# A change to a kernel

A Trainium2 kernel in raw Bass. Each change is traced through the code before it is run; then its result is given, and at the end why.

## The inputs

The reference program's inputs, by name, type and shape:

~~~text
x: float32 [16, 56, 128]
ctx_1024: float32 [16, 1500, 128]
L0_attn_Wqk_t: float32 [128, 128]
L0_attn_Wv_t: float32 [128, 128]
L0_attn_Wo_t: float32 [128, 128]
L0_attn_tau_t: float32 [16, 1, 1]
L0_attn_Wqk_c: float32 [128, 128]
L0_attn_Wv_c: float32 [128, 128]
L0_attn_Wo_c: float32 [128, 128]
L0_attn_tau_c: float32 [8, 1, 1]
L0_attn_ln1_w: float32 [128]
L0_attn_ln1_b: float32 [128]
L0_attn_ln2_w: float32 [128]
L0_attn_ln2_b: float32 [128]
L0_attn_gamma1: float32 [128]
L0_attn_gamma2: float32 [128]
L0_xattn_wq: float32 [128, 128]
L0_xattn_bq: float32 [128]
L0_xattn_wk: float32 [128, 128]
L0_xattn_bk: float32 [128]
L0_xattn_wv: float32 [128, 128]
L0_xattn_bv: float32 [128]
L0_xattn_wo: float32 [128, 128]
L0_xattn_bo: float32 [128]
L0_ffn_gate_w: float32 [8, 128]
L0_ffn_wg: float32 [8, 512, 128]
L0_ffn_wu: float32 [8, 512, 128]
L0_ffn_wd: float32 [8, 128, 512]
~~~

## The kernel

This version passes the check below. Parts that the changes do not touch are left out, as marked.

~~~python
from contextlib import ExitStack
import numpy as np
import concourse.bass as bass
from concourse import mybir
F32 = mybir.dt.float32
F32R = mybir.dt.float32r
ALU = mybir.AluOpType
ACT = mybir.ActivationFunctionType
AX = mybir.AxisListType
B, N, D, S = 16, 56, 128, 1500
H, DH = 16, 8
CH, CD = 8, 16
E, I = 8, 512
EPS = 1e-5
PAIRS = B // 2
PITCH = 64
HQ = H * N
HALF = HQ // 2
KT, KR = 12, S // 12
KC = 3
KW = S // KC
QT7 = HQ // 128
IT = I // 128
TT = B * N // 128
GH = 4
GROUPS = H // GH
SHIFT_ROW = 3 * GH * DH
# ... lines 28 to 33 left out
        self.engine, self.sem, self.n = engine, sem, 0
# ... lines 35 to 40 left out
        self.engine = engine
        return self
def shape_constants():
# ... lines 44 to 57 stand in the diff
        at[name] = (n, a.shape[1])
        lots.append(a.astype(np.float32))
        n += a.shape[1]
    return np.concatenate(lots, axis=1), at
def build(nc, x_in, ctx_in, mats_in, rows_in, cols_in, gate_in, consts_in, const_at, wgu_in, wd_in, out):
    ctx = ExitStack()
    with ctx:
        def sb(name, shape, dt=F32):
            return ctx.enter_context(nc.sbuf_tensor(name, shape, dt))
        def sem(name):
            return ctx.enter_context(nc.semaphore(name))
        PS = ctx.enter_context(nc.psum_tensor("PS", [128, 8, 512], F32))
        X = sb("X", [128, PAIRS, D])
        mats = sb("mats", [128, len(MATS), D])
        rows = sb("rows", [128, len(ROWS), D])
        cols = sb("cols", [128, len(COLS)])
        gate = sb("gate", [128, E])
# ... lines 75 to 78 left out
        C = {n: consts[:, a:a + w] for n, (a, w) in const_at.items()}
# ... lines 80 to 107 left out
        def layernorm_power(pool, number):
            pool.wait_ge(moments_ready, number + 1)
            nc.gpsimd.tensor_scalar(rstd[:, :], moments[:, :, 1], EPS, None, ALU.add).then_inc(eps_added, 1)
# ... lines 111 to 118 left out
                body(n, n % 2, n // 2)
        def exists(n, count):
# ... lines 121 to 132 stand in the diff
        k_projected = sem("k_projected")
        k_ready = sem("k_ready")
        k_lo_ready = sem("k_lo_ready")
# ... lines 136 to 143 stand in the diff
        def load_ctx(sp, b, j):
            sp.dma_start(ctxT[:, j, :], ctx_in[bass.ds(b, 1), :, :].rearrange("a p k -> p (a k)")
                         ).then_inc(ctx_loaded[j], 16)
        def project_keys(pe, b, j, u, c):
            if c == 0:
                pe.wait_ge(ctx_loaded[j], 16 * (u + 1))
            nc.tensor.matmul(MISC[:, 0:KW], MAT["wk"], ctxT[:, j, KW * c:KW * c + KW], start=True, stop=True
                             ).then_inc(k_projected, 1)
        def project_values(pe, b, j, u, c, bank=MISC):
# ... lines 153 to 159 left out
        def first_keys(pe, b):
            for c in range(KC):
                if c > 0:
                    pe.wait_ge(k_ready, KC * b + c)
                project_keys(pe, b, b, 0, c)
        def read_keys(act, b, j, u, c):
            if c == 0:
                if later(b, 2):
                    act.wait_ge(stack_loaded[j], 16 * STACK_DMAS * u)
                    act.wait_ge(max_scored, QT7 * KC * (b - 1))
            if later(b, 1):
                act.wait_ge(k_lo_ready, KC * (b - 1) + c + 1)
            act.wait_ge(k_projected, KC * b + c + 1)
# ... lines 173 to 176 left out
        def lower_keys(pool, b, j, u):
            if later(b, 2):
                pool.wait_ge(stack_loaded[j], 16 * STACK_DMAS * u)
            for c in range(KC):
                pool.wait_ge(k_ready, KC * b + c + 1)
# ... lines 182 to 184 left out
        def read_values(dve, b, j, c, bank=MISC):
            dve.wait_ge(v_projected, KC * b + c + 1)
            if c == 0 and later(b, 2):
                dve.wait_ge(pv_done, KT * (b - 1))
            nc.vector.tensor_tensor(
# ... lines 190 to 192 left out
                .broadcast_to([KR, 4, H // 2, 2 * DH]), ALU.add).then_inc(v_ready, 1)
# ... lines 194 to 196 left out
        with s1:
# ... lines 198 to 247 left out
            out1_added = sem("out1_added")
# ... lines 249 to 272 left out
            with nc.Block() as block:
                @block.sync
                def _(sp):
                    sp.dma_start(X[:, :, :], x_in).then_inc(x_loaded, 16)
                    sp.dma_start(consts[:, :], consts_in).then_inc(consts_loaded, 16)
                    sp.dma_start(cols[:, :], cols_in).then_inc(consts_loaded, 16)
                    sp.dma_start(rows[:, :, :], rows_in).then_inc(consts_loaded, 16)
                    sp.dma_start(mats[:, :, :], mats_in).then_inc(weights_loaded, 16)
                    sp.dma_start(gate[:, :], gate_in).then_inc(weights_loaded, 16)
# ... lines 282 to 284 left out
                def _(pool):
# ... lines 286 to 290 left out
                    def blocks(p, j):
                        if later(p, 2):
                            pool.wait_ge(logits_done, p - 1)
                        if later(p, 1):
# ... lines 295 to 302 left out
                    def turn(p, j, u):
                        if exists(p + 3, PAIRS):
                            blocks(p + 3, 1 - j)
# ... lines 306 to 312 stand in the diff
                def _(act):
                    act.wait_ge(consts_loaded, 48)
# ... lines 315 to 318 left out
                    for c in range(2):
                        act.wait_ge(qk_projected, c + 1)
                        nc.scalar.copy(qkT[:, c * 512:(c + 1) * 512], PS[:, 2 + c, :]).then_inc(qk_read, 1)
                    act.wait_ge(qk_read, 2)
                    def copy_qk(p, j):
                        if later(p, 2):
                            act.wait_ge(logits_done, p - 1)
                        nc.scalar.copy(qk_pair[:, j, :], qkT[:, bass.ts(p, 128)]).then_inc(qk_copied, 1)
                    def copy_v(p, j):
                        nc.scalar.copy(v_pair[:, j, :, :], v_all[:, bass.ts(p, 2), :]).then_inc(v_copied, 1)
# ... lines 329 to 372 left out
                    for c in range(2):
                        act.wait_ge(vc_projected, c + 1)
                        nc.scalar.copy(qkT[:, c * 512:(c + 1) * 512], PS[:, 6 + c, :]).then_inc(vc_ready, 1)
# ... lines 376 to 387 left out
                def _(dve):
# ... lines 389 to 413 left out
                    def shift(p, j):
                        dve.wait_ge(logits_done, p + 1)
                        for a in range(2):
                            last = nc.vector.tensor_reduce(out=row_max[:, j, 8 * a:8 * a + 8], in_=logit_half(j, a),
                                                           axis=AX.X, op=ALU.max)
                        last.then_inc(max_done, 1)
                        dve.wait_ge(max_done, p + 1)
                        if later(p, 2):
                            dve.wait_ge(turned, 4 * (p - 1))
                        for a in range(2):
                            last = nc.vector.tensor_tensor(
                                by_head(probs[:, j, a * HALF:(a + 1) * HALF]), logit_half(j, a),
                                row_max[:, j, 8 * a:8 * a + 8].unsqueeze(2).broadcast_to([128, 8, N]), ALU.subtract)
                        last.then_inc(shifted_ready, 1)
                    def normalise(p, j):
                        dve.wait_ge(exp_ready, p + 1)
                        tile = by_head(probs[:, j, :])
                        nc.vector.tensor_reduce(out=row_sum[:, j, :], in_=tile, axis=AX.X, op=ALU.add).then_inc(sum_done, 1)
                        dve.wait_ge(sum_done, p + 1)
                        nc.vector.reciprocal(row_sum[:, j, :], row_sum[:, j, :]).then_inc(inverse_done, 1)
# ... lines 434 to 442 stand in the diff
                        if p == 1:
                            dve.wait_ge(weights_loaded, 32)
# ... lines 445 to 447 left out
                            for k in range(4):
                                last = nc.vector.tensor_scalar(wo_quarter[:, k, :], wo_scaled[:, 0, :],
                                                               C["quarter"][:, k:k + 1], None, ALU.mult)
# ... lines 451 to 453 left out
                    def add_heads(p):
                        dve.wait_ge(out1_done, p + 1)
                        nc.vector.tensor_tensor(Z[:, bass.ds(p, 1), :], Z[:, bass.ds(p, 1), :], OUT1.unsqueeze(1), ALU.add
                                                ).then_inc(out1_added, 1)
                    def turn(p, j, u):
                        if exists(p + 1, PAIRS):
                            shift(p + 1, 1 - j)
                        if exists(p + 3, PAIRS):
                            blocks(p + 3, 1 - j)
                        if later(p, 1):
                            add_heads(p - 1)
                        if exists(p + 1, PAIRS):
# ... lines 466 to 472 stand in the diff
                    step.mark(nc.vector.memset(gram_left[PITCH // 2:PITCH, :, :], 0.0))
                    step.wait()
                    for c in range(4):
                        dve.wait_ge(qkc_projected, c + 1)
                        for side, r in ((gram_right, PITCH), (gram_left, N)):
# ... lines 478 to 480 left out
                    mask = C["block"].unsqueeze(1).broadcast_to([128, 8, D])
                    for c in range(2):
                        part = gram[:, 8 * c:8 * c + 8, :]
                        dve.wait_ge(gram_done, c + 1)
                        step.mark(nc.vector.scalar_tensor_tensor(
                            part, PS[:, 2 * c:2 * c + 2, :].rearrange("p a (b d) -> p (a b) d", b=4), coef[:, 2:3], mask,
                            ALU.mult, ALU.add))
                        step.wait()
                        nc.vector.tensor_reduce(out=gmin[:, 8 * c:8 * c + 8], in_=part, axis=AX.X, op=ALU.min
                                                ).then_inc(gram_shift, 1)
                    for c in range(2):
                        part, total = gram[:, 8 * c:8 * c + 8, :], gsum[:, 8 * c:8 * c + 8]
# ... lines 493 to 508 left out
                def _(pe):
# ... lines 510 to 513 left out
                                last = nc.tensor.transpose(PS[:, c, 128 * p:128 * p + 128], Y[:, 4 * c + p, :], C["ident"])
# ... lines 515 to 545 left out
                    def turn_probs(p, j, a):
                        for h in range(8):
                            last = nc.tensor.transpose(PS[0:N, 4 + h // 4, 128 * (h % 4):128 * (h % 4) + 128],
                                                       probs[:, j, (8 * a + h) * N:(8 * a + h + 1) * N], C["ident"])
                            if h % 4 == 3:
                                last.then_inc(turned, 1)
                    def attend(p, j):
# ... lines 553 to 555 left out
                        for e in range(2):
                            for k in range(4):
                                last = nc.tensor.matmul(
                                    PS[32 * k:32 * k + 32, 6, 256 * e:256 * e + 256], v_pair[:, j, e, 32 * k:32 * k + 32],
                                    probsT[:, j, 4 * k:4 * k + 4, PITCH * e:PITCH * e + PITCH], start=True, stop=True)
# ... lines 561 to 567 stand in the diff
                            for e in range(2):
                                last = nc.tensor.matmul(PS[PITCH * e:PITCH * e + PITCH, 7, 0:D],
                                                        heads_out[:, j, e, PITCH * k:PITCH * k + PITCH], wo_quarter[:, k, :],
# ... lines 571 to 579 left out
                    def turn(p, j, u):
                        if later(p, 1):
                            project_heads(p - 1, 1 - j)
                        turn_probs(p, j, 0)
                        if exists(p + 2, PAIRS):
                            logit_products(p + 2, j, 0)
                        pe.wait_ge(turned_copied[0], p + 1)
                        if exists(p + 2, PAIRS):
                            logit_squares(p + 2, j, 0)
                        turn_probs(p, j, 1)
                        if exists(p + 2, PAIRS):
                            logit_products(p + 2, j, 1)
                        attend(p, j)
                        if exists(p + 2, PAIRS):
# ... lines 594 to 600 stand in the diff
                    for b in range(B):
                        twice = T2[:, b, :, :].rearrange("p a n -> p (a n)")
                        mm = nc.tensor.matmul(PS[:, 2 + b // 4, 128 * (b % 4):128 * (b % 4) + 128], twice, MAT["Wqk_c"],
# ... lines 604 to 606 left out
                    pe.wait_ge(k_ready, KC)
# ... lines 608 to 610 left out
                    for b in range(B):
# ... lines 612 to 614 left out
                        r = slice(0, PITCH + N)
# ... lines 616 to 630 left out
                    for c in range(2):
                        for p in range(4 * c, 4 * c + 4):
                            for e in range(2):
                                last = nc.tensor.matmul(
                                    PS[PITCH * e:PITCH * e + PITCH, 4 + c, 128 * (p % 4):128 * (p % 4) + 128],
                                    qkT[:, 128 * p + PITCH * e:128 * p + PITCH * e + PITCH], gram[:, 2 * p + e, :],
# ... lines 637 to 640 left out
        w_gate_up = sb("w_gate_up", [128, 2, 2 * I])
        w_down = sb("w_down", [128, 2, IT, D])
        gate_up_loaded = [sem("gate_up_loaded_0"), sem("gate_up_loaded_1")]
        down_loaded = [sem("down_loaded_0"), sem("down_loaded_1")]
        def load_gate_up(sp, e, j):
            sp.dma_start(w_gate_up[:, j, :], wgu_in[bass.ds(e, 1), :, :].rearrange("a p n -> p (a n)")
                         ).then_inc(gate_up_loaded[j], 16)
        def load_down(sp, e, j):
            sp.dma_start(w_down[:, j, :, :], wd_in[bass.ds(e, 1), :, :, :].rearrange("a p t n -> p (a t) n")
                         ).then_inc(down_loaded[j], 16)
        s2 = ExitStack()
        def sb2(name, shape, dt=F32):
# ... lines 653 to 663 stand in the diff
                return 4 + (j + n) % 2 if later(b, 1) else (n + 4) % 6
            def max_chunks(t):
                before = sum(map(sum, MAX_PLACES[EARLY:t])) if t >= EARLY else AHEAD + sum(map(sum, MAX_PLACES[:t]))
                out = []
                for count in MAX_PLACES[t]:
                    out.append(range(before, before + count))
                    before += count
# ... lines 671 to 677 stand in the diff
            q_lo = sb2("q_lo", [128, B * PITCH], F32R)
            k_stack = sb2("k_stack", [SHIFT_ROW + 1, 2, GROUPS, S], F32R)
            q_block_hi = sb2("q_block_hi", [128, 2, HQ], F32R)
            q_block_lo = sb2("q_block_lo", [128, 2, HQ], F32R)
            q_stack = sb2("q_stack", [128, 2, HQ], F32R)
# ... lines 683 to 688 stand in the diff
            y2_turned = sem("y2_turned")
            y2_copied = sem("y2_copied")
            q_projected = sem("q_projected")
            q_split = sem("q_split")
# ... lines 693 to 700 stand in the diff
            p_ready = sem("p_ready")
            o_copied = sem("o_copied")
            den_done = sem("den_done")
            den_inverted = sem("den_inverted")
            o_scaled = sem("o_scaled")
# ... lines 706 to 711 stand in the diff
                    def load_stack(b, j):
                        if isinstance(b, int) and b < 2:
                            sp.wait_ge(k_lo_ready, KC * (b + 1))
                        else:
                            sp.wait_ge(s_done, KT * (b - 1))
                        for q, part in enumerate((k_hi, k_lo, k_hi)):
# ... lines 718 to 729 stand in the diff
                            sp.wait_ge(v_projected, KC * (b + 1))
# ... lines 731 to 736 stand in the diff
                        load_down(sp, e, e)
                @block.gpsimd
                def _(pool):
# ... lines 740 to 742 left out
                    def blocks(b, j):
                        for part, dst in ((q_hi, q_block_hi), (q_lo, q_block_lo)):
                            q = part[:, :].bitcast(F32).rearrange("p (b n) -> p b n", n=PITCH)[:, bass.ds(b, 1), 0:N]
                            nc.gpsimd.tensor_tensor(dst[:, j, :].rearrange("p (h n) -> p h n", h=H),
                                                    q.broadcast_to([128, H, N]),
                                                    C["head"].unsqueeze(2).broadcast_to([128, H, N]), ALU.mult
                                                    ).then_inc(q_blocks, 1)
                    pool.wait_ge(q_split, 1)
                    blocks(0, 0)
                    blocks(1, 1)
# ... lines 753 to 759 stand in the diff
                @block.scalar
                def _(act):
                    for c in range(KC):
                        read_keys(act, 1, 1, 0, c)
# ... lines 764 to 774 stand in the diff
                            act.wait_ge(pv_done, KT * b + t - RING + 1)
                        nc.scalar.activation(P[:, t % RING, :].rearrange("p (a n) -> p a n", a=2),
                                             PS[0:KR, 2 * (t % 2):2 * (t % 2) + 2, 0:HALF], ACT.Exp).then_inc(p_ready, 1)
                    def copy_sums(b):
                        act.wait_ge(pv_done, KT * (b + 1))
# ... lines 780 to 793 stand in the diff
                    copy_sums(B - 1)
                @block.vector
                def _(dve):
                    step = steps_of["dve"].again(dve)
                    layernorm(dve, step, 3, X, Y2, y2_ready)
                    dve.wait_ge(y2_ready, 2)
                    nc.vector.tensor_tensor(X[:, :, :], X[:, :, :], ROW["bo"].unsqueeze(1).broadcast_to([128, PAIRS, D]),
                                            ALU.add).then_inc(o_scaled, 1)
                    projected = PS[:, 2:4, :].rearrange("p a n -> p (a n)")
                    for c, part in enumerate((slice(0, 2 * PITCH), slice(2 * PITCH, B * PITCH))):
                        dve.wait_ge(q_projected, c + 1)
                        step.mark(nc.vector.tensor_scalar(q_all[:, part], projected[:, part], COL["bq"], DH ** -0.5,
                                                          ALU.add, ALU.mult))
                        step.wait()
                        step.mark(nc.vector.tensor_copy(q_hi[:, part], q_all[:, part]))
                        step.wait()
                        nc.vector.tensor_tensor(q_lo[:, part], q_all[:, part], q_hi[:, part].bitcast(F32), ALU.subtract
                                                ).then_inc(q_split, 1)
                    def take_max(b, j, n):
                        dve.wait_ge(max_scored, QT7 * KC * b + n + 1)
                        nc.vector.tensor_reduce(out=chunk_max[:, n // KC, n % KC:n % KC + 1],
                                                in_=PS[:, max_bank(b, j, n), 0:KW], axis=AX.X, op=ALU.max
                                                ).then_inc(max_taken, 1)
                    def join_max(b, a):
# ... lines 818 to 826 stand in the diff
                            for a in range(2):
                                if n == HALF_TILES[a].stop * KC - 1:
                                    join_max(b, a)
# ... lines 830 to 836 stand in the diff
                                                ).then_inc(o_scaled, 1)
                    def residual(b, j, u):
# ... lines 839 to 845 stand in the diff
                        for t in range(KT):
                            first, second, third = max_chunks(t)
                            mb, mj = max_batch(b, j, t)
                            if exists(mb, B):
                                take_chunks(mb, mj, first)
                            if exists(b + 1, B) and t in VALUE_SLOTS:
                                read_values(dve, b + 1, 1 - j, VALUE_SLOTS.index(t))
                            if later(b, 1):
                                if DEN_SLOT <= t < DEN_SLOT + 2:
                                    invert(b - 1, t - DEN_SLOT)
                                if t == DEN_SLOT + 2:
                                    scale_heads(b - 1)
                                if t == OUT_SLOT:
                                    residual(b - 1, 1 - j, u if j == 1 else u - 1)
                            if exists(mb, B):
# ... lines 861 to 868 left out
                def _(pe):
                    pe.wait_ge(v_ready, KC)
# ... lines 871 to 874 left out
                            last = nc.tensor.transpose(PS[:, c, 128 * p:128 * p + 128], Y2[:, 4 * c + p, :], C["ident"])
# ... lines 876 to 880 left out
                    released = [None]
                    def shared_bank(after):
                        if released[0]:
                            pe.wait_ge(*released[0])
                        released[0] = after
                    def max_scores(b, j, n):
                        if n == 0:
                            pe.wait_ge(q_blocks, 2 * b + 1)
                            pe.wait_ge(k_ready, KC * (b + 1))
                        if later(b, 1):
                            pe.wait_ge(max_taken, QT7 * KC * b + n - 1)
                        elif n == 4:
                            pe.wait_ge(q_split, 2)
                        elif n >= 6:
                            pe.wait_ge(max_taken, n - 5)
# ... lines 896 to 919 stand in the diff
                            pe.wait_ge(k_lo_ready, KC * (b + 3))
                        for g in range(GROUPS):
                            o = g % 2 * GH * N
                            last = nc.tensor.matmul(PS[0:KR, 2 * (t % 2) + g // 2, o:o + GH * N],
                                                    k_stack[:, j, g, KR * t:KR * t + KR],
                                                    q_stack[0:SHIFT_ROW + 1, j, g * GH * N:(g + 1) * GH * N],
                                                    start=True, stop=True)
                        last.then_inc(s_done, 1)
                    def weigh(b, j, t):
# ... lines 929 to 935 stand in the diff
                                g = 4 * r + k
                                last = nc.tensor.matmul(PS[32 * k:32 * k + 32, 6, 2 * N * r:2 * N * r + 2 * N],
                                                        values[:, j, t, g, :], P[:, t % RING, 2 * N * g:2 * N * g + 2 * N],
                                                        start=(t == 0 and r == 0), stop=(t == KT - 1),
                                                        skip_group_check=True)
# ... lines 941 to 967 stand in the diff
                            scores(b, j, u, t)
                            if exists(mb, B):
                                for n in first:
                                    max_scores(mb, mj, n)
                            if exists(b + 2, B) and t in KEY_SLOTS:
                                c = KEY_SLOTS.index(t)
                                shared_bank((k_ready, KC * (b + 2) + c + 1))
                                project_keys(pe, b + 2, j, u + 1, c)
                            if exists(b + 1, B) and t in VALUE_SLOTS:
                                c = VALUE_SLOTS.index(t)
                                shared_bank((v_ready, KC * (b + 1) + c + 1))
                                project_values(pe, b + 1, 1 - j, u if j == 0 else u + 1, c)
                            if later(b, 1):
                                if t == DEN_SLOT:
# ... lines 982 to 989 stand in the diff
                            if t in WEIGH_SLOTS:
                                q = WEIGH_SLOTS.index(t) - 1
                                for w in range(QUAD):
                                    if q >= 0:
                                        weigh(b, j, QUAD * q + w)
                                    elif later(b, 1):
                                        weigh(b - 1, 1 - j, KT - QUAD + w)
                            if exists(mb, B):
# ... lines 998 to 1000 left out
                    for w in range(QUAD):
                        weigh(B - 1, 1, KT - QUAD + w)
# ... lines 1003 to 1007 left out
        with s3:
# ... lines 1009 to 1048 left out
            for b in range(B):
                n = 0
                while n < N:
                    tile, row = divmod(N * b + n, 128)
# ... lines 1053 to 1061 left out
            with nc.Block() as block:
                @block.sync
                def _(sp):
                    sp.wait_ge(y3_ready, 2)
                    for b, n, tile, row, size in moves:
                        r0 = PITCH * (b % 2) + n
                        sp.dma_start(X3[row:row + size, tile, :], X[r0:r0 + size, b // 2, :]).then_inc(moved, 16)
                    def period(e, j, u):
                        if not isinstance(e, int) or e + 1 < E:
                            if later(e, 1):
                                sp.wait_ge(y3_ready, 2)
                                sp.wait_ge(w_split, e)
                                load_gate_up(sp, e + 1, 1 - j)
                                sp.wait_ge(y3_ready, 2)
                                sp.wait_ge(down_done, 2 * e)
                                load_down(sp, e + 1, 1 - j)
                    experts(sp, period)
                    sp.wait_ge(summed, FREE_BANKS + 2 * E)
                    sp.dma_start(out, X3[:, :, :]).then_inc(stored, 16)
                    sp.wait_ge(stored, 16)
# ... lines 1082 to 1094 left out
                def _(act):
                    def round_weights(e, j, u):
# ... lines 1097 to 1099 left out
                        nc.scalar.copy(w_hi[:, j, :], w_gate_up[:, j, :]).then_inc(w_rounded, 1)
                    act.wait_ge(x2_ready, B)
                    round_weights(0, 0, 0)
                    for c in range(2):
                        act.wait_ge(y3_turned, c + 1)
                        rows_, part = slice(c * HALF, (c + 1) * HALF), PS[:, c, :].rearrange("p (b n) -> p b n", n=PITCH)
# ... lines 1106 to 1122 left out
                def _(dve):
                    step = steps_of["dve"].again(dve)
                    dve.wait_ge(x2_ready, B)
                    layernorm(dve, step, 4, X, Y3, y3_ready)
                    dve.wait_ge(y3_copied, 2)
                    for c in range(2):
                        part = slice(c * HALF, (c + 1) * HALF)
# ... lines 1130 to 1172 left out
                    def add_outputs(e, j, half):
# ... lines 1174 to 1178 left out
                        dve.wait_ge(down_done, 2 * e + half + 1)
                        dve.wait_ge(summed, FREE_BANKS + 2 * e + half - 1)
# ... lines 1181 to 1201 left out
                def _(pe):
# ... lines 1203 to 1205 left out
                            last = nc.tensor.transpose(PS[:, c, 128 * p:128 * p + 128], Y3[:, 4 * c + p, :], C["ident"])
# ... lines 1207 to 1228 left out
                    def period(e, j, u):
                        down_turn[0] = u if j == 1 else u - 1
                        pe.wait_ge(w_split, e + 1)
                        for k in range(UNITS):
# ... lines 1233 to 1235 left out
                            for side, done in ((0, gate_done), (1, up_done)):
                                w = slice(I * side + 128 * t, I * side + 128 * t + 128)
                                bank = PS[:, 2 * side + k % 2, 0:HALF]
                                hi, lo = (part[:, c * HALF:(c + 1) * HALF] for part in (T_hi, T_lo))
                                nc.tensor.matmul(bank, w_hi[:, j, w], hi, start=True, stop=False)
                                nc.tensor.matmul(bank, w_hi[:, j, w], lo, start=False, stop=False)
                                nc.tensor.matmul(bank, w_lo[:, j, w], hi, start=False, stop=True).then_inc(done, 1)
# ... lines 1243 to 1284 left out
~~~

## The check

Each version is built for the chip and then run in the instruction-level simulator with its race detector on. The run must end, and the outputs must be finite and agree with the reference within bounds. A version can fail by a data race, a semaphore race, a deadlock, NaN or inf, wrong values, a read of memory that it has not written, or a refusal by the build. The simulator fills memory that was never written with NaN and refuses most reads of bytes that still belong to an earlier tile.

## Change 1, to the kernel above

~~~diff
--- before.py
+++ after.py
@@ -44,14 +44,11 @@
     row = np.arange(128)
     ident = np.eye(128)
     head = (row[:, None] // DH == np.arange(H)[None, :]) * 1.0
-    sel = np.zeros((2, 128, 128))
-    for q, part in enumerate((0, 0, 1)):
-        sel[part, row, 32 * q + row % 32] = 1.0
     den = (row[:, None] == 32 * (row[None, :] // 32) + 16) * 1.0
     quarter = (row[:, None] // DH % 4 == np.arange(4)[None, :]) * 1.0
     block = np.where(row[:, None] // CD == row[None, :] // CD, 0.0, OFF_BLOCK)
     before = np.broadcast_to((np.arange(E)[None, :] < np.arange(E)[:, None]) * 1.0, (128, E, E)).reshape(128, -1)
-    parts = {"ident": ident, "neg_ident": -ident, "sel_hi": sel[0], "sel_lo": sel[1], "den": den, "block": block,
+    parts = {"ident": ident, "den": den, "block": block,
              "ones": np.ones((128, 128)), "head": head, "quarter": quarter, "before": before}
     at, lots, n = {}, [], 0
     for name, a in parts.items():
@@ -121,12 +118,11 @@
             return not isinstance(n, int) or n < count
         def later(n, first):
             return not isinstance(n, int) or n >= first
-        sel = sb("sel", [128, 3, 128], F32R)
         ctxT = sb("ctxT", [128, 2, S])
         k_full = sb("k_full", [128, S])
         k_hi = sb("k_hi", [128, 2, S], F32R)
         k_lo = sb("k_lo", [128, 2, S], F32R)
-        max_col = sb("max_col", [128, QT7, 128], F32R)
+        max_turn = sb("max_turn", [128, 2, 128])
         values = sb("values", [KR, 2, KT, H // 2, 32])
         ctx_loaded = [sem("ctx_loaded_0"), sem("ctx_loaded_1")]
         stack_loaded = [sem("stack_loaded_0"), sem("stack_loaded_1")]
@@ -136,8 +132,8 @@
         v_projected = sem("v_projected")
         v_ready = sem("v_ready")
         max_scored = sem("max_scored")
+        STACK_DMAS = 2 * 3 * GROUPS
         pv_done = sem("pv_done")
-        sel_ready = sem("sel_ready")
         cleared = sem("cleared")
         MISC = PS[:, 7, :]
         SPARE = PS[:, 6, :]
@@ -306,7 +302,7 @@
                     pipelined(pool, turn, PAIRS)
                     nc.gpsimd.memset(gram_left[:, :, :], -0.5).then_inc(left_filled, 1)
                     layernorm_power(pool, 2)
-                    nc.gpsimd.memset(max_col[:, :, :].bitcast(F32), 0.0)
+                    nc.gpsimd.memset(max_turn[:, :, :], 0.0)
                     lower_keys(pool, 0, 0, 0)
                     nc.gpsimd.memset(values[:, :, :, :, :], 1.0).then_inc(cleared, 1)
                 @block.scalar
@@ -434,9 +430,6 @@
                         dve.wait_ge(inverse_done, p + 1)
                         nc.vector.tensor_tensor(tile, tile, row_sum[:, j, :].unsqueeze(2).broadcast_to([128, H, N]),
                                                 ALU.mult).then_inc(probs_ready, 1)
-                    nc.vector.tensor_copy(sel[:, 0, :], C["sel_hi"]).then_inc(out1_added, 1)
-                    nc.vector.tensor_copy(sel[:, 1, :], C["sel_lo"])
-                    nc.vector.tensor_copy(sel[:, 2, :], C["neg_ident"]).then_inc(sel_ready, 1)
                     dve.wait_ge(scaled_ready, 1)
                     for p in range(3):
                         blocks(p, p % 2)
@@ -466,7 +459,7 @@
                             normalise(p + 1, 1 - j)
                     pipelined(dve, turn, PAIRS)
                     add_heads(PAIRS - 1)
-                    dve.wait_ge(out1_added, PAIRS + 1)
+                    dve.wait_ge(out1_added, PAIRS)
                     layernorm(dve, step, 2, Z, Y, y_ready)
                     step.mark(nc.vector.tensor_tensor(X[:, :, :], X[:, :, :], Z[:, :, :], ALU.add))
                     dve.wait_ge(left_filled, 1)
@@ -561,7 +554,8 @@
                         last.then_inc(pv1_done, 1)
                     def project_heads(p, j):
                         pe.wait_ge(pv1_copied, p + 1)
-                        pe.wait_ge(out1_added, p + 1)
+                        if later(p, 1):
+                            pe.wait_ge(out1_added, p)
                         if not isinstance(p, int) or p + 1 < PAIRS:
                             pe.wait_ge(probs_ready, p + 2)
                         for k in range(4):
@@ -594,7 +588,7 @@
                             logit_squares(p + 2, j, 1)
                     pipelined(pe, turn, PAIRS)
                     project_heads(PAIRS - 1, 1)
-                    pe.wait_ge(out1_added, PAIRS + 1)
+                    pe.wait_ge(out1_added, PAIRS)
                     first_keys(pe, 0)
                     turn_tokens(1)
                     pe.wait_ge(y_copied, 4)
@@ -653,11 +647,12 @@
             return s2.enter_context(nc.sbuf_tensor(name, shape, dt))
         with s2:
             EARLY = 10
-            MAX_PLACES = [(1, 1, 0), (1, 1, 1), (1, 0, 0), (1, 1, 0), (1, 0, 0), (1, 1, 1),
-                          (1, 0, 0), (1, 1, 0), (1, 1, 0), (1, 1, 0), (0, 1, 0), (1, 0, 0)]
-            KEY_SLOTS, VALUE_SLOTS, STACK_SLOTS, DEN_SLOT, OUT_SLOT = [0, 1, 3], [2, 4, 5], [8, 10], 6, 11
+            MAX_PLACES = [(1, 1, 0), (1, 1, 1), (1, 0, 0), (1, 0, 0), (1, 0, 0), (1, 1, 1),
+                          (1, 0, 0), (1, 1, 0), (1, 1, 0), (1, 0, 0), (1, 1, 0), (1, 1, 0)]
+            KEY_SLOTS, VALUE_SLOTS, TURN_SLOTS, DEN_SLOT, OUT_SLOT = [0, 3, 7], [2, 4, 6], [8, 10], 2, 4
             RING, QUAD, WEIGH_SLOTS = 6, 4, [1, 5, 9]
             HALF_TILES = [slice(0, -(-HALF // 128)), slice(-(-HALF // 128), QT7)]
+            HALF_ROWS = HALF_TILES[0].stop
             assert sum(map(sum, MAX_PLACES)) == QT7 * KC
             AHEAD = sum(map(sum, MAX_PLACES[EARLY:]))
             def max_bank(b, j, n):
@@ -671,7 +666,6 @@
                 return out
             def max_batch(b, j, t):
                 return (b + 2, j) if t >= EARLY else (b + 1, 1 - j)
-            STACK_DMAS = 3 * GROUPS
             q_all = sb2("q_all", [128, B * PITCH])
             Y2 = q_all[:, :].rearrange("p (a d) -> p a d", a=PAIRS)
             q_hi = sb2("q_hi", [128, B * PITCH], F32R)
@@ -683,6 +677,7 @@
             chunk_max = sb2("chunk_max", [128, QT7, KC])
             P = sb2("P", [KR, RING, HQ])
             ones_row = P[:, :, :].rearrange("p a n -> p (a n)")[0:1, 0:S]
+            neg_rows = sb2("neg_rows", [HALF_ROWS, 2, 2, 128], F32R)
             heads_sum = sb2("heads_sum", [128, 4 * N])
             heads_out2 = sb2("heads_out2", [128, 4 * N])
             y2_ready = sem("y2_ready")
@@ -693,8 +688,9 @@
             ones_ready = sem("ones_ready")
             ones_loaded = sem("ones_loaded")
             q_blocks = sem("q_blocks")
-            q_selected = sem("q_selected")
-            q_stacked = sem("q_stacked")
+            max_turned = sem("max_turned")
+            rows_ready = sem("rows_ready")
+            shift_loaded = [sem("shift_loaded_0"), sem("shift_loaded_1")]
             max_taken = sem("max_taken")
             max_ready = sem("max_ready")
             s_done = sem("s_done")
@@ -706,6 +702,7 @@
             out_done = sem("out_done")
             x2_ready = sem("x2_ready")
             OSUM = PS[:, 6, 0:4 * N]
+            OUT2 = PS[:, 6, 4 * N:4 * N + D]
             with nc.Block() as block:
                 @block.sync
                 def _(sp):
@@ -718,12 +715,28 @@
                             for g in range(GROUPS):
                                 sp.dma_start(k_stack[32 * q:32 * q + 32, j, g, :].bitcast(F32),
                                              part[32 * g:32 * g + 32, j, :].bitcast(F32)).then_inc(stack_loaded[j], 16)
+                    def load_queries(b, j):
+                        sp.wait_ge(q_blocks, 2 * (b + 1))
+                        for q, part in enumerate((q_block_hi, q_block_hi, q_block_lo)):
+                            for g in range(GROUPS):
+                                c = slice(g * GH * N, (g + 1) * GH * N)
+                                sp.dma_start(q_stack[32 * q:32 * q + 32, j, c].bitcast(F32),
+                                             part[32 * g:32 * g + 32, j, c].bitcast(F32)).then_inc(stack_loaded[j], 16)
+                    def load_shift(b, j):
+                        for a, tiles in enumerate(HALF_TILES):
+                            sp.wait_ge(rows_ready, 2 * b + a + 1)
+                            c = slice(128 * tiles.start, 128 * tiles.stop)
+                            rows_ = tiles.stop - tiles.start
+                            sp.dma_start(q_stack[SHIFT_ROW:SHIFT_ROW + 1, j, c].bitcast(F32).rearrange("o (t n) -> o t n", n=128),
+                                         neg_rows[0:rows_, j, a, :].bitcast(F32).unsqueeze(0)).then_inc(shift_loaded[j], 16)
                     load_stack(0, 0)
                     sp.wait_ge(ones_ready, 1)
                     for j in range(2):
                         for g in range(GROUPS):
                             sp.dma_start(k_stack[SHIFT_ROW:SHIFT_ROW + 1, j, g, :].bitcast(F32), ones_row
                                          ).then_inc(ones_loaded, 16)
+                    load_queries(0, 0)
+                    load_shift(0, 0)
                     def period(b, j, u):
                         if exists(b + 2, B):
                             sp.wait_ge(cleared, 1)
@@ -731,6 +744,8 @@
                             load_ctx(sp, b + 2, j)
                         if exists(b + 1, B):
                             load_stack(b + 1, 1 - j)
+                            load_queries(b + 1, 1 - j)
+                            load_shift(b + 1, 1 - j)
                     pipelined(sp, period, B)
                     for e in range(2):
                         load_gate_up(sp, e, e)
@@ -753,7 +768,8 @@
                     pool.wait_ge(q_split, 2)
                     def period(b, j, u):
                         if exists(b + 2, B):
-                            pool.wait_ge(q_selected, 2 * (b + 1))
+                            pool.wait_ge(max_scored, QT7 * KC * (b + 1))
+                            pool.wait_ge(stack_loaded[j], 16 * STACK_DMAS * (u + 1))
                             blocks(b + 2, j)
                             lower_keys(pool, b + 2, j, u + 1)
                     pipelined(pool, period, B)
@@ -764,11 +780,12 @@
                     for c in range(2):
                         act.wait_ge(y2_turned, c + 1)
                         nc.scalar.copy(T[:, c * 512:(c + 1) * 512], PS[:, c, :]).then_inc(y2_copied, 1)
-                    def stack_queries(b, j, a):
+                    def negate_rows(b, j, u, a):
                         if a == 0 and later(b, 2):
-                            act.wait_ge(s_done, KT * (b - 1))
-                        act.wait_ge(q_selected, 2 * b + a + 1)
-                        nc.scalar.copy(q_stack[:, j, a * HALF:(a + 1) * HALF], MISC[:, 0:HALF]).then_inc(q_stacked, 1)
+                            act.wait_ge(shift_loaded[j], 32 * u)
+                        act.wait_ge(max_turned, 2 * b + a + 1)
+                        r = slice(0, HALF_TILES[a].stop - HALF_TILES[a].start)
+                        nc.scalar.mul(neg_rows[r, j, a, :], MISC[r, 0:128], -1.0).then_inc(rows_ready, 1)
                     def exps(b, t):
                         act.wait_ge(s_done, KT * b + t + 1)
                         if later(b, 1) or t >= RING:
@@ -780,14 +797,14 @@
                         act.wait_ge(o_scaled, b + 1)
                         nc.scalar.copy(heads_sum[:, :], OSUM).then_inc(o_copied, 1)
                     for a in range(2):
-                        stack_queries(0, 0, a)
+                        negate_rows(0, 0, 0, a)
                     def period(b, j, u):
                         for t in range(KT):
                             exps(b, t)
                             if exists(b + 2, B) and t in KEY_SLOTS:
                                 read_keys(act, b + 2, j, u + 1, KEY_SLOTS.index(t))
-                            if exists(b + 1, B) and t in STACK_SLOTS:
-                                stack_queries(b + 1, 1 - j, STACK_SLOTS.index(t))
+                            if exists(b + 1, B) and t in TURN_SLOTS:
+                                negate_rows(b + 1, 1 - j, u if j == 0 else u + 1, TURN_SLOTS.index(t))
                             if t == WEIGH_SLOTS[0] and later(b, 1):
                                 copy_sums(b - 1)
                     pipelined(act, period, B)
@@ -818,9 +835,9 @@
                         tiles = HALF_TILES[a]
                         dve.wait_ge(max_taken, QT7 * KC * b + tiles.stop * KC)
                         if later(b, 1):
-                            dve.wait_ge(q_selected, 2 * b)
-                        nc.vector.tensor_reduce(out=max_col[:, tiles, SHIFT_ROW], in_=chunk_max[:, tiles, :], axis=AX.X,
-                                                op=ALU.max).then_inc(max_ready, 1)
+                            dve.wait_ge(max_turned, 2 * b)
+                        nc.vector.tensor_reduce(out=max_turn[:, a, 0:tiles.stop - tiles.start], in_=chunk_max[:, tiles, :],
+                                                axis=AX.X, op=ALU.max).then_inc(max_ready, 1)
                     def take_chunks(b, j, chunks):
                         for n in chunks:
                             take_max(b, j, n)
@@ -830,7 +847,7 @@
                     def invert(b, a):
                         half = slice(2 * N * a, 2 * N * a + 2 * N)
                         dve.wait_ge(den_done, b + 1)
-                        nc.vector.reciprocal(heads_out2[:, half], MISC[:, half]).then_inc(den_inverted, 1)
+                        nc.vector.reciprocal(heads_out2[:, half], OSUM[:, half]).then_inc(den_inverted, 1)
                     def scale_heads(b):
                         dve.wait_ge(den_inverted, 2 * b + 2)
                         nc.vector.tensor_tensor(heads_out2[:, :], heads_out2[:, :], heads_sum[:, :], ALU.mult
@@ -839,7 +856,7 @@
                         dve.wait_ge(out_done, b + 1)
                         r = slice(PITCH * j, PITCH * j + N)
                         nc.vector.tensor_tensor(X[r, bass.ds(u, 1), :], X[r, bass.ds(u, 1), :],
-                                                MISC[r, 0:D].unsqueeze(1), ALU.add).then_inc(x2_ready, 1)
+                                                OUT2[r, :].unsqueeze(1), ALU.add).then_inc(x2_ready, 1)
                     take_chunks(0, 0, range(QT7 * KC))
                     take_chunks(1, 1, range(AHEAD))
                     def period(b, j, u):
@@ -896,24 +913,14 @@
                         t, c = n // KC, n % KC
                         nc.tensor.matmul(PS[:, max_bank(b, j, n), 0:KW], q_block_hi[:, j, 128 * t:128 * t + 128],
                                          k_hi[:, j, KW * c:KW * c + KW], start=True, stop=True).then_inc(max_scored, 1)
-                    def select_queries(b, j, a):
-                        pe.wait_ge(q_blocks, 2 * b + 2)
+                    def turn_max(b, a):
                         pe.wait_ge(max_ready, 2 * b + a + 1)
-                        shared_bank((q_stacked, 2 * b + a + 1))
-                        cols_ = slice(a * HALF, (a + 1) * HALF)
-                        nc.tensor.matmul(MISC[:, 0:HALF], sel[:, 0, :], q_block_hi[:, j, cols_], start=True, stop=False)
-                        c0, c1 = a * HALF, (a + 1) * HALF
-                        for t in range(QT7):
-                            lo, hi = max(c0, 128 * t), min(c1, 128 * t + 128)
-                            if lo < hi:
-                                nc.tensor.matmul(MISC[:, lo - c0:hi - c0], max_col[:, t, :],
-                                                 sel[:, 2, lo - 128 * t:hi - 128 * t], start=False, stop=False)
-                        nc.tensor.matmul(MISC[:, 0:HALF], sel[:, 1, :], q_block_lo[:, j, cols_], start=False, stop=True
-                                         ).then_inc(q_selected, 1)
+                        shared_bank((rows_ready, 2 * b + a + 1))
+                        nc.tensor.transpose(MISC[:, 0:128], max_turn[:, a, :], C["ident"]).then_inc(max_turned, 1)
                     def scores(b, j, u, t):
                         if t == 0:
                             pe.wait_ge(stack_loaded[j], 16 * STACK_DMAS * (u + 1))
-                            pe.wait_ge(q_stacked, 2 * (b + 1))
+                            pe.wait_ge(shift_loaded[j], 32 * (u + 1))
                         if later(b, 1) or t >= 2:
                             pe.wait_ge(p_ready, KT * b + t - 1)
                         if t == KT - 1 and exists(b + 2, B):
@@ -929,7 +936,7 @@
                         pe.wait_ge(p_ready, KT * b + t + 1)
                         if t == 0:
                             if later(b, 1):
-                                pe.wait_ge(o_copied, b)
+                                pe.wait_ge(x2_ready, b)
                             pe.wait_ge(v_ready, KC * (b + 1))
                         for r in range(2):
                             for k in range(4):
@@ -941,27 +948,24 @@
                         last.then_inc(pv_done, 1)
                     def denominators(b):
                         pe.wait_ge(o_copied, b + 1)
-                        shared_bank((den_inverted, 2 * b + 2))
-                        nc.tensor.matmul(MISC[:, 0:4 * N], C["den"], heads_sum[:, :], start=True, stop=True
+                        nc.tensor.matmul(OSUM, C["den"], heads_sum[:, :], start=True, stop=True
                                          ).then_inc(den_done, 1)
                     def project_out(b, j):
                         pe.wait_ge(o_scaled, b + 2)
-                        shared_bank((x2_ready, b + 1))
                         for n in range(4):
-                            last = nc.tensor.matmul(MISC[PITCH * j:PITCH * j + N, 0:D], heads_out2[:, N * n:N * n + N],
+                            last = nc.tensor.matmul(OUT2[PITCH * j:PITCH * j + N, :], heads_out2[:, N * n:N * n + N],
                                                     MAT[f"wo{n}"], start=(n == 0), stop=(n == 3))
                         last.then_inc(out_done, 1)
-                    pe.wait_ge(sel_ready, 1)
                     for n in range(QT7 * KC):
                         max_scores(0, 0, n)
                         if n == HALF_TILES[0].stop * KC + 5:
-                            select_queries(0, 0, 0)
-                    select_queries(0, 0, 1)
+                            turn_max(0, 0)
+                    turn_max(0, 1)
                     for n in range(AHEAD):
                         max_scores(1, 1, n)
                     pe.wait_ge(ones_loaded, 16 * 2 * GROUPS)
                     def period(b, j, u):
-                        released[0] = (x2_ready, b - 1) if later(b, 2) else (q_stacked, 2 * (b + 1))
+                        released[0] = (rows_ready, 2 * (b + 1))
                         for t in range(KT):
                             first, second, third = max_chunks(t)
                             mb, mj = max_batch(b, j, t)
@@ -982,8 +986,8 @@
                                     denominators(b - 1)
                                 if t == OUT_SLOT:
                                     project_out(b - 1, 1 - j)
-                            if exists(b + 1, B) and t in STACK_SLOTS:
-                                select_queries(b + 1, 1 - j, STACK_SLOTS.index(t))
+                            if exists(b + 1, B) and t in TURN_SLOTS:
+                                turn_max(b + 1, TURN_SLOTS.index(t))
                             if exists(mb, B):
                                 for n in second:
                                     max_scores(mb, mj, n)
~~~

### Trace

1. The hunks in order.
 - Constants: `sel_hi`, `sel_lo`, `neg_ident` go.
 - SBUF: `sel`, `max_col` go; `max_turn` [128,2,128] comes.
 - `STACK_DMAS` becomes 2·3·4 = 24; `sel_ready` goes.
 - Pool clears `max_turn`.
 - DVE loses three `sel` copies, one of which raised `out1_added`; four waits on it drop by one.
 - `MAX_PLACES`, `KEY_SLOTS`, `VALUE_SLOTS`, `TURN_SLOTS`, `DEN_SLOT`, `OUT_SLOT` change; `HALF_ROWS`, `neg_rows`, `max_turned`, `rows_ready`, `shift_loaded` and `OUT2` (bank 6, columns 224:352) come.
 - SP gains `load_queries` and `load_shift`.
 - Pool waits on `max_scored` and `stack_loaded`.
 - ACT: `negate_rows` replaces `stack_queries`.
 - DVE: `join_max`, `invert`, `residual` are redirected.
 - PE: `turn_max` replaces `select_queries`; `weigh`, `denominators`, `project_out` move to bank 6.

2. `out1_added`. `add_heads(p)` is now the only printed source, so after p it holds p+1. `project_heads(p)` waits for p when p ≥ 1: for p=1 value 1, for p=7 value 7. The final waits ask for 8. No extra count is expected. Other uses, if any, are left out. Printed code reads none of the three dropped constants.

3. Space. `sel` (1536 B), three constants (1536 B) and `max_col` (3584 B) go per partition; `max_turn` (1024 B) and `neg_rows` (2048 B) come. The total shrinks.

4. Chunk schedule. The places sum to 2+3+1+1+1+3+1+2+2+1+2+2 = 21 = QT7·KC. AHEAD is 4. In a period the next batch takes n=4,5 at t=0, 6–8 at t=1, 9, 10, 11 at t=2–4, 12–14 at t=5, then 15; 16,17; 18,19; and 20 at t=9. `join_max` a=0 falls at t=4 and a=1 at t=9; `turn_max` runs at t=8 and t=10, after both. At t=10 and 11, n=0..3 of batch b+2 write `chunk_max` tiles 0 and 1, after both joins in DVE order. They need `k_ready` KC·(b+3), met by the last key slot, t=7.

5. `max_turn`. HALF=448, so the tiles split as 0:4 and 4:7. The reduce writes 4 or 3 columns; the remainder holds the Pool zeros, so the transpose reads only written bytes. Pool's clear precedes `blocks`, whose `q_blocks` gates `max_scores`, hence `max_taken` and the join. Reuse: batch b waits `max_turned` ≥ 2b, both turns of b−1. The fp32 transpose writes 128 columns of bank 7. This closes.

6. Bank 7 chain. A period starts with `(rows_ready, 2*(b+1))`; the previous period ended with `turn_max(b,1)`, which set exactly that. Slots run keys 0, values 2, keys 3, values 4, values 6, keys 7, turns 8 and 10; each waits for its predecessor's reader. The first `turn_max(0,0)` has no released entry. Does ACT's last read of batch 1's keys come first? ACT runs `read_keys(act, 1, ...)` before its `y2_copied` copies; the Trainium skill's TensorE page gives ACT as strict FIFO. PE reaches `turn_max(0,0)` through `max_ready`, which descends from `q_split` and the query projection. The projection's own wait is left out, but its input T is written by those copies.

7. `neg_rows`. ACT writes rows 0:4 or 0:3 from PSUM, a legal read. For batch b it waits `shift_loaded[j]` ≥ 32u, two DMAs per earlier batch of that slot. Batch 2 has u=1, so 32; batch 3, called from j=0, u=1, also gets u=1 on slot 1. `load_shift` waits `rows_ready` 2b+a+1. `scores` wants 32(u+1), the full sum, so two DMAs sharing the semaphore give no false pass.

8. `q_stack` rows 0:96. Pieces hi, hi, lo meet key pieces hi, lo, hi. Group g takes rows 32g:32g+32 and columns 224g:224g+224, the nonzero block for four heads. Row 96 is the shift. Reuse for b ≥ 2 stands behind `sp.wait_ge(s_done, KT * (b - 1))` in `load_stack`, earlier on SP. Each batch adds 24 increments of 16, and every reader waits for multiples of 384. Pool's rewrite of `q_block_*[j]` waits both for max scoring of batch b and for those DMAs.

9. The shift DMA's addresses. The destination `q_stack[96:97, j, c]` viewed as "o t n" is 1×4×128 in one partition. The source is `neg_rows[0:rows_, j, a, :].bitcast(F32).unsqueeze(0)`, 1×4×128 with a leading dimension of size one and the partitions second. Element counts and order agree: row t, query n goes to column 128t+n. Is it legal? The Trainium skill's DMA page warns that a non-leading SBUF dimension stepping partitions mis-addresses, since the DGE takes the partition from dim 0. Taken literally, this would read partition 0 at steps of 512 elements, past `neg_rows`. If size-1 leading dimensions are dropped, the partition step becomes dim 0 and the copy is right. The printed lines do not show which form is emitted, nor whether the simulator follows flat indexing. The suspicion stays open.

10. SP order and deadlock. Period b runs `load_ctx(b+2)`, `load_stack(b+1)`, `load_queries(b+1)`, `load_shift(b+1)`. The last waits for t=8 and t=10 of PE's period b. The next ctx load comes after, needed at t=0 of period b+1; PE needs nothing else from SP in between. Pool's `blocks(b+2)` waits for batch b's loads, which precede `scores(b,0)`. No cycle appears.

11. Bank 6 timing. At t=1 PE weighs the last quad of b−1; ACT copies OSUM after `pv_done` 12b. At t=2 `denominators` waits `o_copied` b before overwriting OSUM; DVE inverts at t=2 and 3 after `den_done`. At t=4 `scale_heads` raises `o_scaled` to b+1 (one initial increment plus b), and `project_out` waits for that same value, so both inversions have finished reading. `residual` follows `out_done`. At t=5 `weigh(b, 0)` waits `x2_ready` b. Bank 6 therefore has one user at a time. `start=True` clears bits, not data, and finished sums are not added to again; OUT2 ends at column 352 of 512.

12. Engine cycle at t=4. PE's value projection waits `k_ready` from ACT at t=3; DVE reads values, scales, then waits `out_done`; PE's `project_out` comes after its value matmul. At t=5, chunk n=13 before the weigh needs 12 chunks of that batch taken, finished at DVE's t=4. ACT's exp at t=6 needs the first weigh of t=5, whose P tiles 0..3 are ready. The order advances.

13. Weighing. Buffer reuse, counts and bank ownership all close. The riskiest new access is the partition-to-row DMA of `neg_rows`: its data is ordered by `sp.wait_ge(rows_ready, 2 * b + a + 1)`, its shapes agree, and its leading dimension has size one. If that form is mis-addressed, NaN, an unwritten read or wrong values would follow; a refusal is also conceivable. The forecast is a pass, with that addressing as the remaining doubt.

Verdict before the run: it passes the check (chance of passing: 66 in 100).

### Result

The version was refused by the build.

~~~text
ValueError: I-1203: neuron-cc cannot compile the DMA traced at kernel.py:730. Its source access pattern on neg_rows is [[1, 1], [512, 4], [1, 128]] ([step, count] in elements, after Bass reshaped it to match the other side), starting at element 0. Dim 0 has a step of 1, but dim 0 on SB visits partitions, which are 512 elements apart in this tensor. To stay inside one partition, make that partition dim 0 with a count of 1 and put the steps in later dims, for example tile[p : p + 1, :].rearrange("o (a b) -> o a b", b=...). To visit several partitions, step a multiple of 512 elements, or issue one DMA for each step of dim 0.
  line 1287, in kernel: got = run_bass_kernel_spmd(nc, [arrays], core_ids=[0]).results[0]["out"]
~~~

## Trying a fix

Step 9 found this access and left it open: `unsqueeze(0)` puts a size-one dimension before the partitions of `neg_rows`. The message prints the result as `[[1, 1], [512, 4], [1, 128]]`, with 512, the partition pitch, outside dim 0. One DMA per row is needed, with counts to match.

~~~diff
--- before.py
+++ after.py
@@ -726,8 +726,8 @@
                         for a, tiles in enumerate(HALF_TILES):
                             sp.wait_ge(rows_ready, 2 * b + a + 1)
-                            c = slice(128 * tiles.start, 128 * tiles.stop)
-                            rows_ = tiles.stop - tiles.start
-                            sp.dma_start(q_stack[SHIFT_ROW:SHIFT_ROW + 1, j, c].bitcast(F32).rearrange("o (t n) -> o t n", n=128),
-                                         neg_rows[0:rows_, j, a, :].bitcast(F32).unsqueeze(0)).then_inc(shift_loaded[j], 16)
+                            for t in range(tiles.start, tiles.stop):
+                                r = t - tiles.start
+                                sp.dma_start(q_stack[SHIFT_ROW:SHIFT_ROW + 1, j, 128 * t:128 * t + 128].bitcast(F32),
+                                             neg_rows[r:r + 1, j, a, :].bitcast(F32)).then_inc(shift_loaded[j], 16)
                     load_stack(0, 0)
                     sp.wait_ge(ones_ready, 1)
@@ -783,5 +783,5 @@
                     def negate_rows(b, j, u, a):
                         if a == 0 and later(b, 2):
-                            act.wait_ge(shift_loaded[j], 32 * u)
+                            act.wait_ge(shift_loaded[j], 16 * QT7 * u)
                         act.wait_ge(max_turned, 2 * b + a + 1)
                         r = slice(0, HALF_TILES[a].stop - HALF_TILES[a].start)
@@ -921,5 +921,5 @@
                         if t == 0:
                             pe.wait_ge(stack_loaded[j], 16 * STACK_DMAS * (u + 1))
-                            pe.wait_ge(shift_loaded[j], 32 * (u + 1))
+                            pe.wait_ge(shift_loaded[j], 16 * QT7 * (u + 1))
                         if later(b, 1) or t >= 2:
                             pe.wait_ge(p_ready, KT * b + t - 1)
~~~

Each DMA now copies one partition's 128 contiguous elements to partition 96, the form the `ones_row` load already uses. A batch raises `shift_loaded[j]` by 4 + 3 = 7 DMAs of 16, or 112, and both waits ask for the full sum. Space is unchanged. What remains is a second fault that the refusal hid, in the new chunk schedule, the bank 6 sharing or a left-out line; the counts and orders in print close, so a pass is likely. Chance of passing: 82 in 100.

The patched version passed the check.

The run confirms that one DMA per row builds, and that the raised counts let the whole check pass; the patched version was not run on a chip. The patch cures the fault for the check and keeps the change's shift row loaded by DMA. It adds no wait, but gives up moving each half in a single transfer: seven DMAs a batch replace two. The two new wait values were not tested apart from the split.

## Why change 1 failed

The deciding rule is that an SBUF side of a DMA takes its partitions from dim 0 alone, as the message says and the Trainium skill's DMA page states; a leading count of one does not lift it. Before the change no DMA made this row: `max_col` and `sel[:, 2, ...]` placed it by matmul in `MISC`, and ACT copied it into `q_stack`.

On a chip. The build refuses this version, so no program exists and nothing reaches a chip.

The trace in hindsight. Step 9 found the place and cited the right warning, then left it open on the thought that "If size-1 leading dimensions are dropped, the partition step becomes dim 0 and the copy is right". Nothing printed supported that dropping, and the destination's "o t n" view kept the same three dimensions. Step 13 then weighed a refusal as merely "conceivable" and forecast a pass.

Step 1 counts four waits on `out1_added` that drop by one; the diff shows three, one on DVE and two on PE. Step 4's "after both" is wrong for t=8: that `turn_max` precedes the a=1 join at t=9, and needs only its own join, at t=4. Step 1 also says that `weigh` moves to bank 6, but it wrote bank 6 before the change too; only its wait changes, from `o_copied` to `x2_ready`. None of these changes the result. The patched version's pass bears out the forecast for the rest of the change, as far as the check reaches.

To carry over. For a plain DMA, write out the [step, count] list of each SBUF side: if a view, such as one made by `unsqueeze(0)`, leaves the partition step in a later dimension, the access breaks the dim-0 rule even with a leading count of one.
